# A change to a kernel

A Trainium2 kernel in Tile. Each change is traced through the code before it is run; then its result is given, and at the end why.

## The reference

~~~python
import numpy as np
import jax
import jax.numpy as jnp
def _softmax(x, axis=-1):
    return jax.nn.softmax(x, axis=axis)
def _gelu(x):
    return jax.nn.gelu(x, approximate=True)
def _silu(x):
    return jax.nn.silu(x)
def _sigmoid(x):
    return jax.nn.sigmoid(x)
def _layernorm(x, axis=-1, eps=1e-05):
    m = jnp.mean(x, axis=axis, keepdims=True)
    v = jnp.var(x, axis=axis, keepdims=True)
    return (x - m) / jnp.sqrt(v + eps)
def _scatter_add(tgt, idx, src, axis=0):
    return tgt.at[idx].add(src)
def _segment_sum(src, seg, n):
    return jax.ops.segment_sum(src, seg, n)
kernel_name = 'mk_gnn_ffn_d1_gnn_r8_dfbb2b'
def setup_inputs(seed: int=0):
    np.random.seed(seed)
    _w = jnp.asarray
    def _rec_inputs():
        import jax
        import jax.numpy as jnp
        _gk = jax.random.key(seed)
        x = -0.0003713 + 1 * jax.random.normal(jax.random.fold_in(_gk, 1), (6250, 256), jnp.float32)
        src = jax.random.randint(jax.random.fold_in(_gk, 2), (100000,), 0, 6250, jnp.int32)
        dst = jnp.minimum((6250 * jax.random.uniform(jax.random.fold_in(_gk, 3), (100000,)) ** 2.0).astype(jnp.int32), 49999)
        _o = jnp.argsort(dst, stable=True)
        src = src[_o]
        dst = dst[_o]
        return (x, src, dst)
    x, src, dst = _rec_inputs()
    def _L0_gnn_setup():
        import jax, jax.numpy as jnp
        import numpy as np
        N, IN_CH, HEADS, OUT_CH, E = (6250, 256, 4, 64, 100000)
        key = jax.random.key(seed)
        k1, k2, k3, k4, k5 = jax.random.split(key, 5)
        x = jax.random.normal(k1, (N, IN_CH), dtype=jnp.float32)
        edge_index = jax.random.randint(k2, (2, E), 0, N, dtype=jnp.int64)
        bw = float(np.sqrt(6.0 / (IN_CH + HEADS * OUT_CH)))
        ba = float(np.sqrt(6.0 / (HEADS + OUT_CH)))
        weight = jax.random.uniform(k3, (IN_CH, HEADS * OUT_CH), jnp.float32, -bw, bw)
        attn_l = jax.random.uniform(k4, (HEADS, OUT_CH), jnp.float32, -ba, ba)
        attn_r = jax.random.uniform(k5, (HEADS, OUT_CH), jnp.float32, -ba, ba)
        return {'x': x, 'edge_index': edge_index, 'weight': weight, 'attn_l': attn_l, 'attn_r': attn_r}
    _L0_gnn_all = _L0_gnn_setup()
    _L0_gnn_in = {k: v for k, v in _L0_gnn_all.items() if k in ('weight', 'attn_l', 'attn_r')}
    del _L0_gnn_all
    def _L0_ffn_setup():
        import jax, jax.numpy as jnp
        import numpy as np
        NUM_EXPERTS = 8
        TOP_K = 2
        B, S, D = (8, 1024, 256)
        def _moe(tokens, router_w, w1, b1, w2, b2):
            N = tokens.shape[0]
            E = router_w.shape[0]
            logits = tokens.astype(jnp.float32) @ router_w.astype(jnp.float32).T
            probs = jax.nn.softmax(logits, axis=-1)
            rw, re = jax.lax.top_k(probs, TOP_K)
            if TOP_K > 1:
                rw = rw / jnp.maximum(rw.sum(-1, keepdims=True), 1e-12)
            rw = rw.astype(tokens.dtype)
            combine = jnp.zeros((N, E), tokens.dtype).at[jnp.arange(N)[:, None], re].set(rw)
            out = tokens
            for e in range(E):
                h = jax.nn.gelu(tokens @ w1[e] + b1[e], approximate=False)
                y = h @ w2[e] + b2[e]
                out = out + combine[:, e:e + 1] * y
            return out
        key = jax.random.key(seed)
        ks = jax.random.split(key, 4)
        scale = 1.0 / np.sqrt(D).astype(np.float32)
        return {'input_embeddings': jax.random.normal(ks[0], (B, S, D), jnp.float32), 'router_w': jax.random.normal(ks[1], (NUM_EXPERTS, D), jnp.float32) * scale, 'w1': jax.random.normal(ks[2], (NUM_EXPERTS, D, D), jnp.float32) * scale, 'b1': jnp.zeros((NUM_EXPERTS, D), jnp.float32), 'w2': jax.random.normal(ks[3], (NUM_EXPERTS, D, D), jnp.float32) * scale, 'b2': jnp.zeros((NUM_EXPERTS, D), jnp.float32)}
    _L0_ffn_all = _L0_ffn_setup()
    _L0_ffn_in = {k: v for k, v in _L0_ffn_all.items() if k in ('router_w', 'w1', 'b1', 'w2', 'b2')}
    del _L0_ffn_all
    return {'x': x, 'src': src, 'dst': dst, 'L0_gnn_weight': _L0_gnn_in['weight'], 'L0_gnn_attn_l': _L0_gnn_in['attn_l'], 'L0_gnn_attn_r': _L0_gnn_in['attn_r'], 'L0_ffn_router_w': _L0_ffn_in['router_w'], 'L0_ffn_w1': _L0_ffn_in['w1'], 'L0_ffn_b1': _L0_ffn_in['b1'], 'L0_ffn_w2': _L0_ffn_in['w2'], 'L0_ffn_b2': _L0_ffn_in['b2']}
def reference(x, src, dst, L0_gnn_weight, L0_gnn_attn_l, L0_gnn_attn_r, L0_ffn_router_w, L0_ffn_w1, L0_ffn_b1, L0_ffn_w2, L0_ffn_b2):
    import jax
    import jax.numpy as jnp
    def _L0_gnn_ref(x, edge_index, weight, attn_l, attn_r):
        import jax, jax.numpy as jnp
        import numpy as np
        N, IN_CH, HEADS, OUT_CH, E = (6250, 256, 4, 64, 100000)
        heads, out_ch = attn_l.shape
        n = x.shape[0]
        xt = jnp.matmul(x, weight).reshape(-1, heads, out_ch)
        row, col = (edge_index[0], edge_index[1])
        alpha_l = jnp.einsum('ehd,hd->eh', xt[row], attn_l)
        alpha_r = jnp.einsum('ehd,hd->eh', xt[col], attn_r)
        alpha = jax.nn.softmax(jax.nn.leaky_relu(alpha_l + alpha_r, 0.01), axis=1)
        tmp = jnp.einsum('nh,nhd->nd', alpha[:n], xt[col[:n]])
        out = jnp.broadcast_to(tmp[:, None, :], (n, heads, out_ch))
        return out.reshape(n, heads * out_ch)
    def _L0_ffn_ref(input_embeddings, router_w, w1, b1, w2, b2):
        import jax, jax.numpy as jnp
        import numpy as np
        NUM_EXPERTS = 8
        TOP_K = 2
        B, S, D = (8, 1024, 256)
        def _moe(tokens, router_w, w1, b1, w2, b2):
            N = tokens.shape[0]
            E = router_w.shape[0]
            logits = tokens.astype(jnp.float32) @ router_w.astype(jnp.float32).T
            probs = jax.nn.softmax(logits, axis=-1)
            rw, re = jax.lax.top_k(probs, TOP_K)
            if TOP_K > 1:
                rw = rw / jnp.maximum(rw.sum(-1, keepdims=True), 1e-12)
            rw = rw.astype(tokens.dtype)
            combine = jnp.zeros((N, E), tokens.dtype).at[jnp.arange(N)[:, None], re].set(rw)
            out = tokens
            for e in range(E):
                h = jax.nn.gelu(tokens @ w1[e] + b1[e], approximate=False)
                y = h @ w2[e] + b2[e]
                out = out + combine[:, e:e + 1] * y
            return out
        b, s, d = input_embeddings.shape
        tokens = input_embeddings.reshape(b * s, d)
        return _moe(tokens, router_w, w1, b1, w2, b2).reshape(b, s, d)
    edge_index = jnp.stack([src, dst])
    x = x + _L0_gnn_ref(_layernorm(x, axis=-1), edge_index, L0_gnn_weight, L0_gnn_attn_l, L0_gnn_attn_r)
    x = x + _L0_ffn_ref(_layernorm(x, axis=-1)[None], L0_ffn_router_w, L0_ffn_w1, L0_ffn_b1, L0_ffn_w2, L0_ffn_b2)[0]
    return x
_drawn_inputs = setup_inputs
def setup_inputs(seed=0):
    import zlib
    import numpy as np
    out = dict(_drawn_inputs(seed))
    spreads = {'L0_ffn_b1': (0.0, 0.353), 'L0_ffn_b2': (0.0, 0.1)}
    factors = {}
    for name, (base, spread) in spreads.items():
        noise = np.random.default_rng([zlib.crc32(name.encode()), seed]).standard_normal(out[name].shape)
        drawn = base * np.exp(spread * noise) if base else spread * noise
        out[name] = jnp.asarray(drawn.astype(out[name].dtype))
    for name, factor in factors.items():
        out[name] = (out[name] * factor).astype(out[name].dtype)
    return out
~~~

## The kernel

This version passes the check below. Parts that the changes do not touch are left out, as marked.

~~~python
from contextlib import ExitStack
import concourse.bass as bass
import concourse.tile as tile
from concourse import mybir
from concourse.masks import make_identity
from concourse._compat import with_exitstack
from concourse.ap import dram_disjoint_views
FP = mybir.dt.float32
BF = mybir.dt.bfloat16
I32 = mybir.dt.int32
AF = mybir.ActivationFunctionType
ALU = mybir.AluOpType
AX = mybir.AxisListType
PSUM = bass.MemoryType.PSUM
DRAM = bass.MemoryType.DRAM
EPS = 1e-5
@with_exitstack
def kernel_body(
    ctx: ExitStack,
    tc: tile.TileContext,
    x: bass.AP,
    src: bass.AP,
    dst: bass.AP,
    weight: bass.AP,
    attn_l: bass.AP,
    attn_r: bass.AP,
    router_w: bass.AP,
    w1: bass.AP,
    b1: bass.AP,
    w2: bass.AP,
    b2: bass.AP,
    out: bass.AP,
):
    nc = tc.nc
    N, D = x.shape
    H, OC = attn_l.shape
    NE, _, F = w1.shape
    P = 128
    NT = -(-N // P)
    LAST = N - (NT - 1) * P
    GROUPS = [(0, 10), (10, 10), (20, 9), (29, 10), (39, 10)]
    NG = len(GROUPS)
    GT = max(n for _, n in GROUPS)
    DC = D // 128
    FC = F // 128
    HD = H * OC
    PATH = []
    for a in range(NE - 1):
        later = list(range(a + 1, NE))
        first = PATH[-1][1] if PATH and PATH[-1][1] > a else later[0]
        later.remove(first)
        PATH += [(a, b) for b in [first, *later]]
# ... lines 53 to 59 stand in the diff
    MEAN = AR + H
    C = MEAN + 1
    U = D
    ONE = U + OC
    TWO = ONE + NE
    LOG = TWO + NE
# ... lines 66 to 73 stand in the diff
    ps = ctx.enter_context(tc.tile_pool(name="ps", bufs=2, space=PSUM))
    dram = ctx.enter_context(tc.tile_pool(name="dram", bufs=1, space=DRAM))
    ctx.enter_context(tc.manual_schedule())
    def wide(v, n):
        return v.rearrange("p (t k) -> p t k", k=1).to_broadcast([v.shape[0], v.shape[1], n])
    def long(v, n):
# ... lines 80 to 85 stand in the diff
    b2_all = big[:, FC * NE * D : (FC + 1) * NE * D]
    b1_cols = const.tile([128, NE, FC], FP, name="b1_cols")
    count_up = const.tile([128, 128], FP, name="count_up")
    number = const.tile([128, 1], FP, name="number")
    ident = const.tile([128, 128], FP, name="ident")
    ident_b = const.tile([128, 128], BF, name="ident_b")
    held_by = const.tile([TS, NS], I32, name="held_by")
    dst_sb = held.tile([P, NT], I32, name="dst_sb")
    xs = [held.tile([P, n, R], FP, name=f"x{g}") for g, (_, n) in enumerate(GROUPS)]
    w_sb = held.tile([128, DC, C], FP, name="w_sb")
    QUARTER = 32
    own = held.tile([128, DC, QUARTER], FP, name="own")
    al_sb = held.tile([P, 3, H, NT], BF, name="al_sb")
    own_r = held.tile([P, NT, NE], FP, name="own_r")
    huge_b = held.tile([128, 128], BF, name="huge_b")
    ones_b = held.tile([128, 128], BF, name="ones_b")
    before_b = held.tile([P, P], BF, name="before_b")
    order = held.tile([P, NE], FP, name="order")
    pairs = held.tile([P, NPAIR], FP, name="pairs")
    member = held.tile([NS, NE, NPAIR], FP, name="member")
    minus_half = held.tile([P, GT], FP, name="minus_half")
    half_c = const.tile([P, 2], FP, name="half_c")
    eps_c = held.tile([P, 1], FP, name="eps_c")
# ... lines 109 to 118 stand in the diff
    assert NT <= BIG + NOWN + min(NOWN, GROUPS[0][1])
    xd_own = held.tile([P, NOWN * D], FP, name="xd_own")
    def xd(t):
        k, of = (t - NOWN, big) if NOWN <= t < NOWN + BIG else (t % (NOWN + BIG), xd_own)
        return of[:, k * D : (k + 1) * D]
    def x_of(t):
        g = max(k for k in range(NG) if GROUPS[k][0] <= t)
        return xs[g][:, t - GROUPS[g][0], :D]
    work = early.enter_context(tc.tile_pool(name="work", bufs=2))
    small = early.enter_context(tc.tile_pool(name="small", bufs=2))
    def tiny(name, n, bufs=2):
        return small.tile([P, n], FP, name=name, bufs=bufs, tag=name)
    setup = ctx.enter_context(ExitStack())
    first_pool = setup.enter_context(tc.tile_pool(name="setup", bufs=1))
    raw = first_pool.tile([128, DC, HD], FP, name="raw")
    rows = first_pool.tile([NE, D], FP, name="rows")
    att = first_pool.tile([2 * H, OC], FP, name="att")
    edges = [first_pool.tile([NT, P], I32, name=name) for name in ("dst_rows", "src_rows")]
    whole = (NT - 1) * P
    for of in edges:
        nc.vector.memset(of, 0)
    g_last, n_last = GROUPS[-1]
    nc.vector.memset(xs[-1][96:, n_last - 1, :D], 0.0)
    x_v = x[0:whole, :].rearrange("(t p) d -> p t d", p=P)
    for of, e in zip(edges, (dst, src)):
        nc.sync.dma_start(of[: NT - 1, :], e[0:whole].rearrange("(t p) -> t p", p=P))
        nc.sync.dma_start(of[NT - 1 :, :LAST], e[whole:N].rearrange("(t p) -> t p", t=1))
        if e is dst:
            nc.sync.dma_start(xs[0][:, :4, :D], x_v[:, :4, :])
    nc.scalar.dma_start(raw, weight.rearrange("(c p) f -> p c f", p=128))
    nc.scalar.dma_start(rows, router_w)
    for k, a in enumerate((attn_r, attn_l)):
        nc.scalar.dma_start(att[k * H : (k + 1) * H, :], a)
    for g, (t0, n) in enumerate(GROUPS):
        for k in range(0, n, 4):
            m = min(4, NT - 1 - t0 - k, n - k)
            if m > 0 and t0 + k > 0:
                nc.sync.dma_start(xs[g][:, k : k + m, :D], x_v[:, t0 + k : t0 + k + m, :])
    for p0, p1 in ((0, 96), (96, LAST)):
        nc.sync.dma_start(xs[-1][p0:p1, n_last - 1, :D], x[whole + p0 : whole + p1, :])
    for of, pattern, k in ((count_up, [[1, 128]], 0), (number, [[0, 1]], 1)):
        nc.gpsimd.iota(
            of, pattern=pattern, base=0, channel_multiplier=k,
# ... lines 162 to 183 left out
    def turn(of, t0, n):
        blocks = []
        for c in range(DC):
            pt = ps.tile([128, n * P], FP, name="pt", tag="t")
# ... lines 188 to 195 left out
    PARTS = [(0, 12), (12, 12), (24, 12), (36, 13)]
    OWN = [
# ... lines 198 to 250 left out
    for c in range(DC):
        for k in range(H // 2):
            pt = ps.tile([128, 128], FP, name="pt", tag="t")
# ... lines 254 to 267 left out
    for k, (op, by) in enumerate(
        ((ALU.bitwise_and, P - 1), (ALU.logical_shift_right, P.bit_length() - 1))
    ):
        part = edges[0] if k else first_pool.tile([NT, P], I32, name="src_part")
# ... lines 272 to 313 left out
        for k, to in enumerate((member, other)):
# ... lines 315 to 330 left out
    def source_statistics(q):
        t0, n = PARTS[q]
# ... lines 333 to 345 left out
    def back(k):
        q, t0, n = OWN[k]
# ... lines 348 to 354 left out
    def source_end(q):
        t0, n = PARTS[q]
# ... lines 357 to 360 left out
        pa, at = pas.pop(q), slice(t0, t0 + n)
# ... lines 362 to 370 left out
    def root(to, of):
        nc.gpsimd.tensor_scalar(of, of, EPS, None, ALU.add)
        nc.gpsimd.tensor_tensor(to, of, minus_half[:, : of.shape[1]], ALU.pow)
    pxss, sqs, rstd_ds = {}, {}, {}
    def features(g, i, blocks, k):
# ... lines 376 to 382 left out
            pxss[g] = work.tile([P, GROUPS[g][1], C], FP, name="pxs")
            sqs[g] = tiny("sq", GROUPS[g][1], 3)
        pxs = pxss[g]
        nc.scalar.copy(pxs[:, i, :], px)
        junk = work.tile([P, D], FP, name="junk", bufs=1)
        nc.scalar.activation(
            junk, xd(GROUPS[g][0] + i), AF.Square, bias=pxs[:, i, MEAN:], scale=ROOT_D,
            accum_out=sqs[g][:, i : i + 1],
# ... lines 391 to 395 left out
    def look_up(g, i, n):
        if i == 0:
            ags[g] = small.tile([P, GROUPS[g][1], H], FP, name="ag", tag="ag")
        pl = ps.tile([P, n, H, NT], FP, name="pl", tag="m")
        for k in range(n):
            t = GROUPS[g][0] + i + k
            for part in range(3):
                nc.tensor.matmul(
                    pl[:, k, :, :], high_1[:, t * P : (t + 1) * P],
                    al_sb[:, part, :, :], start=(part == 0), stop=False,
                )
            nc.tensor.matmul(
                pl[:, k, :, :], huge_b,
                low_0[:, t : t + 1, :].to_broadcast([P, H, NT]), start=False, stop=True,
            )
        return lambda: nc.vector.tensor_reduce(ags[g][:, i : i + n, :], pl, AX.X, ALU.max)
    exs = {}
    def attend_1(g):
        n = GROUPS[g][1]
        z = small.tile([P, n, H], FP, name="z")
        nc.vector.tensor_tensor(
            z, pxss[g][:, :, AR : AR + H], wide(rstd_ds[g], H), ALU.mult
        )
        nc.vector.tensor_tensor(z, z, ags.pop(g), ALU.add)
        lr = small.tile([P, n, H], FP, name="lr")
        nc.vector.scalar_tensor_tensor(lr, z, 0.01, z, op0=ALU.mult, op1=ALU.max)
        m = tiny("m", n)
        nc.vector.tensor_reduce(m, lr, AX.X, ALU.max)
        nc.vector.tensor_tensor(lr, lr, wide(m, H), ALU.subtract)
        exs[g] = lr
    def exponents(g):
        lr, n = exs[g], GROUPS[g][1]
        ex = small.tile([P, n, H], FP, name="ex")
        nc.scalar.activation(ex, lr, AF.Exp)
        exs[g] = ex
    def attend_2(g):
        ex, n = exs.pop(g), GROUPS[g][1]
        s = tiny("s", n)
        nc.vector.tensor_reduce(s, ex, AX.X, ALU.add)
        nc.vector.reciprocal(s, s)
        nc.vector.tensor_tensor(s, s, rstd_ds.pop(g), ALU.mult)
        alpha = small.tile([P, n, H], FP, name="alpha")
        nc.vector.tensor_tensor(alpha, ex, wide(s, H), ALU.mult)
        exs[g] = alpha
    def attend_3(g, i, n):
        at = slice(i, i + n)
        v = pxss[g][:, at, :AR].rearrange("p t (h k) -> p t h k", k=HB)
        nc.vector.tensor_tensor(
            v, v,
            exs[g][:, at, :].rearrange("p t (h k) -> p t h k", k=1)
            .to_broadcast([P, n, H, HB]), ALU.mult,
        )
        nc.vector.tensor_tensor(v[:, :, 0:2, :], v[:, :, 0:2, :], v[:, :, 2:4, :], ALU.add)
        nc.vector.tensor_tensor(
            xs[g][:, at, U : U + HB], v[:, :, 0, :], v[:, :, 1, :], ALU.add
        )
    table = dram.tile([NT * P, R], FP, name="table")
    table_v = table.rearrange("(t p) r -> p t r", p=P)
    ranks = {}
    def route(g):
        row, at, n = xs[g], group(g), GROUPS[g][1]
        def first_of(v, name, one):
            e = small.tile([P, n, NE], FP, name="eq")
            nc.vector.scalar_tensor_tensor(
                e, v, 0.0, long(order, n), op0=ALU.is_ge, op1=ALU.mult
            )
            f = tiny(f"{name}f", n)
            nc.vector.tensor_reduce(f, e, AX.X, ALU.max)
            nc.vector.tensor_tensor(one, long(order, n), wide(f, NE), ALU.is_equal)
            return f
        logits = small.tile([P, n, NE], FP, name="logits")
        one1 = row[:, :, ONE : ONE + NE]
        nc.vector.tensor_tensor(logits, own_r[:, at, :], one1, ALU.add)
        m1 = tiny("m1", n)
        nc.vector.tensor_reduce(m1, logits, AX.X, ALU.max)
        nc.vector.tensor_tensor(logits, logits, wide(m1, NE), ALU.subtract)
        yield
        f1 = first_of(logits, "a", one1)
        yield
        rest = small.tile([P, n, NE], FP, name="rest")
        nc.vector.scalar_tensor_tensor(
            rest, one1, -3e38, logits, op0=ALU.mult, op1=ALU.add
        )
        nc.vector.tensor_reduce(row[:, :, LOG], rest, AX.X, ALU.max)
        nc.vector.tensor_tensor(
            rest, rest, row[:, :, LOG:].to_broadcast([P, n, NE]), ALU.subtract
# ... lines 482 to 500 stand in the diff
            pk[:, 1:, :], ones_b, mine[:, 0:1, :].to_broadcast([P, n, NPAIR]),
            start=True, stop=False,
        )
        nc.tensor.matmul(pk[:, 1:n, :], before_b, mine[:, 1:, :], start=False, stop=False)
        for i in range(1, n):
            nc.tensor.matmul(
                pk[:, i + 1 :, :], ones_b, mine[:, i : i + 1, :].to_broadcast([P, n - i, NPAIR]),
                start=False, stop=(i == n - 1),
# ... lines 509 to 524 stand in the diff
    pace = held.tile([P, 1], FP, name="pace")
    def paced(t, n, of):
        nc.gpsimd.tensor_copy(pace[: of.shape[0]], of)
        for i in range(t, min(t + n, NT)):
            gather(i)
    fillers = {
        1: weights_columns,
        2: pair_tables,
        7: lambda: nc.vector.tensor_tensor(
            low_0[:, :NT, :], long(count_up[:, :NT], NT), wide(low, NT), ALU.not_equal
        ),
        8: lambda: nc.vector.tensor_scalar(
            high_1[:, : NT * P], high_1[:, : NT * P], number, None, ALU.is_equal
        ),
    }
    FEATURES = [
        (g, b, min(4, n - b)) for g, (_, n) in enumerate(GROUPS) for b in range(0, n, 4)
    ]
    def turn_features(k):
        g, b, n = FEATURES[k]
        return turn(xd, GROUPS[g][0] + b, n)
    source_statistics(0)
    for k, (q, t0, n) in enumerate(OWN):
        after = turn(x_of, *OWN[k + 1][1:]) if k + 1 < len(OWN) else turn_features(0)
# ... lines 549 to 564 left out
    def load_experts():
        for c in range(FC):
            nc.sync.dma_start(
                b1_cols[:, :, c : c + 1],
                b1[:, c * 128 : (c + 1) * 128].rearrange("e (p o) -> p e o", o=1),
            )
        for c in range(FC):
            nc.sync.dma_start(
                we2[:, c, :].rearrange("p (e f) -> p e f", f=D),
                w2[:, c * 128 : (c + 1) * 128, :].rearrange("e p f -> p e f"),
            )
    def load_biases():
        nc.sync.dma_start(
            b2_all, bass.AP(tensor=b2.tensor, offset=b2.offset, ap=[[0, 128], [1, NE * D]])
        )
# ... lines 580 to 595 stand in the diff
            pending.pop(0)()
    def tasks(g):
        n = GROUPS[g][1]
        at = {i: [] for i in range(n)}
        def put(i, what):
            at[min(i, n - 1)].append(what)
        if g >= 1:
            f = g - 1
            m = GROUPS[f][1]
            put(1, lambda: attend_1(f))
            put(2, lambda: exponents(f))
            put(2, lambda: attend_2(f))
            for i in range(0, m, 3):
                put(3 + i // 3, lambda i=i: attend_3(f, i, min(3, m - i)))
            steps = route(f)
            for i in range(5):
                put(7 + i // 2, lambda: next(steps))
        if g >= 2:
            f2 = g - 2
            put(1, lambda: rank(f2))
# ... lines 616 to 623 stand in the diff
        if b == 0:
            at = tasks(g)
        after = None
        for j in range(n):
            i = b + j
            features(g, i, blocks, j)
            t = GROUPS[g][0] + i
            if t % 2 == 0 and t + AHEAD < NT:
                paced(t + AHEAD, 2, pxss[g][:, i, :1])
            if j == 0 and k + 1 < len(FEATURES):
# ... lines 634 to 636 left out
                pending.append(look_up(g, i - 1, 2))
            elif i == GROUPS[g][1] - 1:
                pending.append(look_up(g, i, 1))
            if i == GROUPS[g][1] - 1:
                feature_root(g)
                if g == 2:
                    counting()
            for what in at[i]:
                what()
        blocks = after
# ... lines 647 to 655 stand in the diff
    steps = route(z)
    for _ in steps:
        pass
    rank(z)
    ranked(z)
    def keep_on(n):
# ... lines 662 to 669 stand in the diff
    starts = held.tile([P, NPAIR], FP, name="starts")
# ... lines 671 to 703 stand in the diff
                to[:, :, at], steps_b[:, :k, :n], long(of[:, at], k), ALU.is_equal
            )
        nc.vector.tensor_scalar(
            by[:, 0, :, at], of_slice[:, :, at], number, None, ALU.mult
        )
# ... lines 709 to 717 stand in the diff
        nc.vector.tensor_scalar(
            edge[:, k : k + 1], number[:NS], float(TS), float(k * TS), ALU.mult, ALU.add
        )
    has = small.tile([NS, NPAIR], FP, name="has", bufs=1)
    nc.vector.tensor_scalar(has, ends[:NS], edge[:, 0:1], None, ALU.is_gt)
    nc.vector.scalar_tensor_tensor(
        has, starts[:NS], edge[:, 1:2], has, op0=ALU.is_lt, op1=ALU.mult
    )
    nc.vector.scalar_tensor_tensor(
        has, count[:NS], 0.0, has, op0=ALU.is_gt, op1=ALU.mult
    )
    nc.vector.tensor_tensor(member, member, long(has, NE), ALU.mult)
    takes = small.tile([NS, NE], FP, name="takes", bufs=1)
    nc.vector.tensor_reduce(takes, member, AX.X, ALU.max)
    upto = small.tile([NS, NE], FP, name="upto", bufs=1)
    nc.vector.tensor_tensor_scan(upto, takes, takes, zero[:NS], op0=ALU.add, op1=ALU.bypass)
    every = small.tile([NS, 1], BF, name="every", bufs=1)
    nc.vector.tensor_copy(every, upto[:, NE - 1 :])
    pu = ps.tile([NS, 1], FP, name="pu", tag="r")
    nc.tensor.matmul(pu, before_b[:NS, :NS], every, start=True, stop=True)
    fields = small.tile([NS, 2, NE], BF, name="fields", bufs=1)
    nc.vector.tensor_scalar(
        fields[:, 0, :], number[:NS].to_broadcast([NS, NE]), -float(NS - 1), None, ALU.add
    )
    nc.vector.tensor_scalar(fields[:, 1, :], count_up[:NS, :NE], -float(NE), None, ALU.add)
    unit = small.tile([NS, NE], FP, name="unit", bufs=1)
    nc.vector.tensor_scalar(unit, upto, pu, float(2 * NU - 1), ALU.add, ALU.add)
    nc.vector.scalar_tensor_tensor(
        unit, takes, -2.0 * NU, unit, op0=ALU.mult, op1=ALU.add
    )
    is_unit = work.tile([NS, NE, NU], BF, name="is_unit", tag="tT", bufs=4)
    nc.vector.tensor_tensor(
        is_unit, long(count_up[:NS, :NU], NE), wide(unit, NU), ALU.is_equal
    )
    tile_of = small.tile([TS, NS], FP, name="tile_of", bufs=1)
    nc.vector.tensor_copy(tile_of, pi[:, 1, :])
    nc.vector.scalar_tensor_tensor(
        held_by, tile_of, float(P), pi[:, 0, :], op0=ALU.mult, op1=ALU.add
    )
    xrs, toks, norms, w1s, hids = ({} for _ in range(5))
    TOGETHER = [(0, 1)] + [(s, min(2, NS - s)) for s in range(1, NS, 2)]
    def fetch(k):
        s0, n = TOGETHER[k]
        xr = const.tile([TS, 2, R], FP, name="xr", bufs=XR)
        for i in range(n):
            nc.gpsimd.indirect_dma_start(
                out=xr[:, i, :], out_offset=None, in_=table[:, :],
                in_offset=bass.IndirectOffsetOnAxis(
                    ap=held_by[:, s0 + i : s0 + i + 1], axis=0
                ),
            )
        xrs[k] = xr
    XR = 4
    for k in range(3):
        fetch(k)
    pf = ps.tile([1, 2, NU], FP, name="pf2", tag="r")
    for k in range(2):
        for e in range(NE):
            nc.tensor.matmul(
# ... lines 777 to 783 stand in the diff
    nc.vector.tensor_scalar(which[:, 2, :], which[:, 1, :], float(NE - 1), None, ALU.min)
    for_act = const.tile([1, NU], I32, name="for_act")
    nc.vector.tensor_copy(for_act, which[:, 2, :])
    for_pe = const.tile([1, NU, 2], I32, name="for_pe")
    for_dve = const.tile([1, NU, 3], I32, name="for_dve")
    for k, of in ((0, 0), (1, 2)):
        nc.vector.tensor_scalar(for_pe[:, :, k], which[:, of, :], float(D), None, ALU.mult)
    nc.vector.tensor_copy(for_dve[:, :, 0:2], for_pe)
    nc.vector.scalar_tensor_tensor(
        for_dve[:, :, 2], which[:, 0, :], float(NE + 1), which[:, 1, :],
        op0=ALU.mult, op1=ALU.add,
    )
    early.close()
    late = ctx.enter_context(tc.tile_pool(name="late", bufs=3))
    tokT = late.tile([128, NS * D], FP, name="tokT", bufs=1)
# ... lines 799 to 805 stand in the diff
    at_act, at_pe, at_dve, at_sp = {}, {}, {}, {}
    def last(s):
        return min(2 * s + 1 + NPAIR - 1, NU - 1)
    def low_slice(u):
        return min(s for s in range(NS) if last(s) >= u)
    def norm(k):
        s0, n = TOGETHER[k]
        xr = xrs[k]
        xv = xr[:, :n, :D].rearrange("p s (h d) -> p s h d", d=OC)
        nc.vector.tensor_tensor(
            xv, xv,
            xr[:, :n, U : U + OC].rearrange("p s (h d) -> p s h d", h=1)
            .to_broadcast([TS, n, H, OC]),
            ALU.add,
        )
        yield
        stats = late.tile([TS, 2, 6], FP, name="stats2")
        mv = late.tile([TS, 2, 2], FP, name="mv2")
        for i in range(n):
            nc.vector.bn_stats(stats[:, i, :], xr[:, i, :D])
        for i in range(n):
            nc.vector.bn_aggr(mv[:, i, :], stats[:, i, :])
        nm = late.tile([TS, 5, 2], FP, name="nm")
        scale, bias, more, second, log = (nm[:, i, :n] for i in range(5))
        nc.gpsimd.tensor_scalar(mv[:, :n, 1], mv[:, :n, 1], EPS, None, ALU.add)
        nc.gpsimd.tensor_tensor(scale, mv[:, :n, 1], half_c[:, :n], ALU.pow)
        yield
        nc.vector.tensor_tensor(log, scale, xr[:, :n, LOG], ALU.mult)
        nc.vector.scalar_tensor_tensor(
            bias, mv[:, :n, 0], -1.0, scale, op0=ALU.mult, op1=ALU.mult
        )
        nc.vector.tensor_scalar(more, scale, 1.0, None, ALU.add)
        tok = late.tile([TS, 2, D], FP, name="tok")
        for i in range(2):
            if i < n:
                nc.scalar.activation(
                    tok[:, i, :], xr[:, i, :D], AF.Identity, bias=bias[:, i : i + 1],
                    scale=scale[:, i : i + 1],
# ... lines 844 to 846 left out
        nc.scalar.activation(second, log, AF.Tanh, scale=0.5)
        for i in range(2):
            if i < n:
                s = s0 + i
                nc.scalar.activation(
                    acc[:, s * D : (s + 1) * D], xr[:, i, :D], AF.Identity,
                    bias=bias[:, i : i + 1], scale=more[:, i : i + 1],
# ... lines 854 to 856 left out
        nc.vector.tensor_tensor(
            xr[:, :n, TWO : TWO + NE], xr[:, :n, TWO : TWO + NE],
# ... lines 859 to 861 left out
        for i in range(n):
            to = (s0 + i) * (NE + 1)
# ... lines 864 to 868 left out
    def turn_slice(s):
        tok = toks.pop(s)
        pt = ps.tile([128, DC, TS], FP, name="pt2", tag="t")
# ... lines 872 to 876 left out
    def name_units(u):
        n = min(LOADS, NU - u)
        why = "sums of at most one entry each"
        for engine, of, to, k in (
            (ENGINES.SP, for_act[0:1, u : u + n], at_sp, 4),
            (ENGINES.Activation, for_act[0:1, u : u + n], at_act, 1),
            (ENGINES.PE, for_pe[0:1, u : u + n, :].rearrange("o u k -> o (u k)"), at_pe, 2),
            (ENGINES.DVE, for_dve[0:1, u : u + n, :].rearrange("o u k -> o (u k)"), at_dve, 3),
        ):
            _, vals = nc.values_load_multi_w_load_instructions(
                of, engines=[engine], min_val=0, max_val=NS * D,
                skip_runtime_bounds_check_because=why,
            )
            if k == 4:
                for i in range(n):
                    to[u + i] = nc.s_assert_within(vals[i], 0, NE - 1, skip_runtime_bounds_check_because=why)
                continue
            for i in range(n):
                a, b = low_slice(u + i), min((u + i) // 2, NS - 1)
                bounds = {
                    1: [(0, NE - 1)],
                    2: [(a * D, b * D), (0, (NE - 1) * D)],
                    3: [
                        (a * D, b * D), (0, (NE - 1) * D),
# ... lines 901 to 903 left out
                to[u + i] = [
# ... lines 905 to 909 left out
    def fill(u):
        w = late.tile([128, DC * F], FP, name="w", bufs=6)
        nc.sync.dma_start(
            w.rearrange("p (c f) -> p c f", f=F),
            w1_v[bass.ds(at_sp[u], 1), :, :, :].rearrange("o p c f -> (o p) c f"),
        )
        w1s[u] = w
    def first(u):
        w = w1s.pop(u)
        ph = ps.tile([128, FC, TS], FP, name="ph", tag="m")
        rows_at = at_pe[u][0]
        for j in range(FC):
            for c in range(DC):
                nc.tensor.matmul(
                    ph[:, j, :], w[:, c * F + j * 128 : c * F + (j + 1) * 128],
                    tokT[:, bass.ds(rows_at + c * TS, TS)],
                    start=(c == 0), stop=(c == DC - 1),
                )
        hid = late.tile([128, FC, TS], FP, name="hid", bufs=LAG + 2)
        for j in range(FC):
            nc.scalar.activation(
                hid[:, j, :], ph[:, j, :], AF.Gelu, bias=b1_cols[:, :, j][:, bass.ds(at_act[u][0], 1)]
            )
        hids[u] = hid
    def second(u):
        hid = hids.pop(u)
        py = ps.tile([TS, D], FP, name="py", tag="px")
        for j in range(FC):
            nc.tensor.matmul(
                py, hid[:, j, :], we2[:, j, bass.ds(at_pe[u][1], D)],
                start=(j == 0), stop=(j == FC - 1),
            )
        to = acc[:, bass.ds(at_dve[u][0], D)]
        share = shares[:, bass.ds(at_dve[u][2], 1)]
# ... lines 944 to 950 stand in the diff
            in_=acc[:n, s * D : (s + 1) * D], in_offset=None,
        )
    LAG = 2
    name_units(0)
    for u in range(4):
        fill(u)
    norms = [norm(k) for k in range(2)]
    def go_on(k, n):
        for _ in range(n):
            next(norms[k], None)
    go_on(0, 3)
    go_on(1, 2)
    turn_slice(0)
# ... lines 964 to 1010 left out
    for i, (shape, dtype) in enumerate(_OUTS):
# ... lines 1012 to 1018 left out
~~~

## The check

Each version is built for the chip and then run in the instruction-level simulator with its race detector on. The run must end, and the outputs must be finite and agree with the reference within bounds. A version can fail by a data race, a semaphore race, a deadlock, NaN or inf, wrong values, a read of memory that it has not written, or a refusal by the build. The simulator fills memory that was never written with NaN and refuses most reads of bytes that still belong to an earlier tile. Tile gives a tile its slot at its first write; tiles of one tag take their slots in the order in which the code first writes them, while other ready work may be reordered; a deadlock over slots is found when the kernel is built. The race detector takes semaphore waits and drains, with what follows from them, as order. Queue order serves between TensorE's matmuls and transposes, except in the row-tile case below; on another engine it does not order a compute instruction's write after an earlier compute instruction's read, whatever the distance. It also counts as data races, when nothing orders them, two engines on one PSUM bank and 32-partition quadrant, reads included; two matmuls from different row tiles of one tiling mode into one bank and quadrant; and two Pool instructions in which different Q7 cores both read or both write the same 16 partitions, the cores being counted from each operand's start partition. A wait on an engine's compute instruction covers its earlier compute instructions. Most reads of SBUF or PSUM bytes last written under another tensor's name are refused, padding included.

## Change 1, to the kernel above

~~~diff
--- before.py
+++ after.py
@@ -53,7 +53,9 @@
     assert all(set(p) & set(q) for p, q in zip(PATH, PATH[1:]))
     NPAIR = len(PATH)
     TS = 128
-    NS = -(-N // TS)
+    ND = 2
+    NTS = NT - ND
+    NS = -(-(N - ND * P) // TS)
     NU = 2 * NS + NPAIR - 1
     HB = OC + NE
     AR = H * HB
@@ -66,8 +68,9 @@
     R = LOG + 1
     HUGE = 2.0**127
     ROOT_D = D**-0.5
-    assert sum(n for _, n in GROUPS) == NT == NS and HD == D and F == D and NE == 8
+    assert sum(n for _, n in GROUPS) == NT and NTS == NS and NTS % 2 == 1 and HD == D and F == D and NE == 8
     assert 96 <= LAST < P
+    out_parts = dram_disjoint_views(out, NS + 1)
     const = ctx.enter_context(tc.tile_pool(name="const", bufs=1))
     early = ctx.enter_context(ExitStack())
     held = early.enter_context(tc.tile_pool(name="held", bufs=1))
@@ -80,6 +83,8 @@
         return v.rearrange("p (t k) -> p t k", t=1).to_broadcast([v.shape[0], n, v.shape[1]])
     def group(g):
         return slice(GROUPS[g][0], sum(GROUPS[g]))
+    def sorted_of(g):
+        return slice(max(GROUPS[g][0] - ND, 0), sum(GROUPS[g]) - ND)
     BIG = 31
     big = const.tile([128, BIG * D], FP, name="big")
     we2 = big[:, : FC * NE * D].rearrange("p (c k) -> p c k", c=FC)
@@ -109,10 +114,11 @@
     zero = held.tile([P, 1], FP, name="zero")
     valid = held.tile([P, 1], FP, name="valid")
     counts = held.tile([P, NG + 1, NPAIR], FP, name="counts")
-    mine_all = held.tile([P, NT, NPAIR], BF, name="mine_all")
-    rank_all = held.tile([P, NT], FP, name="rank_all")
+    mine_all = held.tile([P, NTS, NPAIR], BF, name="mine_all")
+    rank_all = held.tile([P, NTS], FP, name="rank_all")
     outside = held.tile([P, 1], FP, name="outside")
     NTE = NT + NT % 2
+    NTO = NTS + NTS % 2
     high_1 = held.tile([P, NTE * P], BF, name="high_1")
     low_0 = held.tile([P, NTE, NT], BF, name="low_0")
     NOWN = 9
@@ -482,19 +488,23 @@
         )
         yield
         f2 = first_of(rest, "b", row[:, :, TWO : TWO + NE])
-        nc.sync.dma_start(table_v[:, at, :], row)
+        k = ND if g == 0 else 0
+        nc.sync.dma_start(table_v[:, at.start + k : at.stop, :], row[:, k:, :])
         yield
         pair = tiny("pair", n)
         nc.vector.tensor_tensor(pair, f1, f2, ALU.add)
-        mine = mine_all[:, at, :]
-        nc.vector.tensor_tensor(mine, long(pairs, n), wide(pair, NPAIR), ALU.is_equal)
+        mine = mine_all[:, sorted_of(g), :]
+        nc.vector.tensor_tensor(
+            mine, long(pairs, n - k), wide(pair[:, k:], NPAIR), ALU.is_equal
+        )
         if g == NG - 1:
             nc.vector.tensor_scalar(
                 mine[:, n - 1, :], mine[:, n - 1, :], valid, None, ALU.mult
             )
         yield
     def rank(g):
-        n, mine = GROUPS[g][1], mine_all[:, group(g), :]
+        mine = mine_all[:, sorted_of(g), :]
+        n = mine.shape[1]
         pk = ps.tile([P, n + 1, NPAIR], FP, name="rank", tag="r")
         nc.tensor.matmul(pk[:, 0, :], before_b, mine[:, 0, :], start=True, stop=True)
         nc.tensor.matmul(
@@ -509,16 +519,17 @@
             )
         ranks[g] = pk
     def ranked(g):
-        n, pk = GROUPS[g][1], ranks.pop(g)
+        pk = ranks.pop(g)
+        n = pk.shape[1] - 1
         nc.vector.tensor_tensor(
             counts[:, g + 1, :], counts[:, g, :], pk[:, n, :], ALU.add
         )
         mr = small.tile([P, n, NPAIR], FP, name="mr", tag="mr", bufs=1)
-        nc.vector.tensor_tensor(mr, pk[:, :n, :], mine_all[:, group(g), :], ALU.mult)
-        nc.vector.tensor_reduce(rank_all[:, group(g)], mr, AX.X, ALU.add)
+        nc.vector.tensor_tensor(mr, pk[:, :n, :], mine_all[:, sorted_of(g), :], ALU.mult)
+        nc.vector.tensor_reduce(rank_all[:, sorted_of(g)], mr, AX.X, ALU.add)
         if g == NG - 1:
             nc.vector.tensor_tensor(
-                rank_all[:, NT - 1 :], rank_all[:, NT - 1 :], outside, ALU.add
+                rank_all[:, NTS - 1 :], rank_all[:, NTS - 1 :], outside, ALU.add
             )
     AHEAD = 20
     OWN_FROM = len(OWN) - AHEAD // 2
@@ -580,16 +591,146 @@
     mid = early.enter_context(tc.tile_pool(name="mid", bufs=2))
     CUT = 26
     steps_b = mid.tile([P, TS, CUT], BF, name="steps_b", bufs=1)
-    count_b = mid.tile([P, NTE], BF, name="count_b", bufs=1)
+    count_b = mid.tile([P, NTO], BF, name="count_b", bufs=1)
     def counting():
         nc.gpsimd.iota(
             steps_b, pattern=[[1, TS], [0, CUT]], base=0, channel_multiplier=0,
             allow_small_or_imprecise_dtypes=True,
         )
         nc.gpsimd.iota(
-            count_b, pattern=[[1, NTE]], base=0, channel_multiplier=0,
+            count_b, pattern=[[1, NTO]], base=ND, channel_multiplier=0,
             allow_small_or_imprecise_dtypes=True,
         )
+    UNSORTED = [(d, e) for d in range(ND) for e in range(NE)]
+    spare = [big[:, k * D : (k + 1) * D] for k in range((FC + 1) * NE, BIG)]
+    d_acc, d_tok, d_y = spare[:ND], spare[ND : 2 * ND], spare[2 * ND :][:3]
+    d_nm = mid.tile([P, 8, ND], FP, name="d_nm", bufs=1)
+    d_sum, d_mean, d_var, d_scale, d_bias, d_more, d_log, d_second = (
+        d_nm[:, i, :] for i in range(8)
+    )
+    d_share = mid.tile([P, ND, NE], FP, name="d_share", bufs=1)
+    d_row = xs[0]
+    w1_parts = {}
+    d_of = {}
+    def load_unsorted(k):
+        e0, e1 = ((0, 6), (6, NE))[k]
+        of = held.tile([128, (12, 11)[k] * D], FP, name=f"unsorted{k}", tag=f"x{k + 1}")
+        for e in range(e0, e1):
+            w1_parts[e] = of[:, (e - e0) * DC * F : (e - e0 + 1) * DC * F]
+            nc.sync.dma_start(
+                w1_parts[e].rearrange("p (c f) -> p c f", f=F),
+                w1[e : e + 1, :, :].rearrange("o (c p) f -> p (o c) f", p=128),
+            )
+        if k:
+            at = 2 * DC * F
+            d_of["tokT"] = of[:, at : at + ND * D]
+            at += ND * D
+            d_of["hid"] = [of[:, at + i * D : at + (i + 1) * D] for i in range(3)]
+            at += 3 * D
+            d_of["b2"] = of[:NE, at : at + D]
+            d_of["shareT"] = of[:NE, at + D : at + D + ND * P]
+            nc.sync.dma_start(d_of["b2"], b2)
+    def complete():
+        for d in range(ND):
+            v = d_row[:, d, :D].rearrange("p (h k) -> p h k", k=OC)
+            nc.gpsimd.tensor_tensor(
+                v, v, d_row[:, d : d + 1, U : U + OC].to_broadcast([P, H, OC]), ALU.add
+            )
+    def sums():
+        for d in range(ND):
+            nc.scalar.activation(
+                d_y[0], d_row[:, d, :D], AF.Identity, accum_out=d_sum[:, d : d + 1]
+            )
+        nc.gpsimd.tensor_scalar(d_mean, d_sum, -1.0 / (ROOT_D * ROOT_D * ROOT_D), None, ALU.mult)
+    def squares():
+        for d in range(ND):
+            nc.scalar.activation(
+                d_y[0], d_row[:, d, :D], AF.Square, bias=d_mean[:, d : d + 1],
+                scale=1.0 / ROOT_D, accum_out=d_var[:, d : d + 1],
+            )
+        root(d_scale, d_var)
+        nc.gpsimd.tensor_scalar(d_mean, d_mean, ROOT_D, None, ALU.mult)
+        nc.gpsimd.tensor_tensor(d_bias, d_mean, d_scale, ALU.mult)
+        nc.gpsimd.tensor_scalar(d_more, d_scale, 1.0, None, ALU.add)
+        nc.gpsimd.tensor_tensor(d_log, d_scale, d_row[:, :ND, LOG], ALU.mult)
+        nc.gpsimd.tensor_tensor(
+            d_row[:, :ND, TWO : TWO + NE], d_row[:, :ND, TWO : TWO + NE],
+            d_row[:, :ND, ONE : ONE + NE], ALU.subtract,
+        )
+    def scaled():
+        for to, by in ((d_tok, d_scale), (d_acc, d_more)):
+            for d in range(ND):
+                nc.scalar.activation(
+                    to[d], d_row[:, d, :D], AF.Identity, bias=d_bias[:, d : d + 1],
+                    scale=by[:, d : d + 1],
+                )
+    def turn_unsorted():
+        for d in range(ND):
+            pt = ps.tile([128, DC, P], FP, name="pt4", tag="t")
+            for c in range(DC):
+                nc.tensor.transpose(pt[:, c, :], d_tok[d][:, c * 128 : (c + 1) * 128], ident)
+            nc.scalar.copy(
+                d_of["tokT"][:, d * D : (d + 1) * D].rearrange("p (c t) -> p c t", t=P), pt
+            )
+    def unsorted_shares():
+        nc.scalar.activation(d_second, d_log, AF.Tanh, scale=0.5)
+        nc.gpsimd.tensor_scalar(d_second, d_second, 0.5, 0.5, ALU.mult, ALU.add)
+        for d in range(ND):
+            nc.gpsimd.tensor_scalar(
+                d_share[:, d, :], d_row[:, d, TWO : TWO + NE], d_second[:, d : d + 1], None,
+                ALU.mult,
+            )
+        nc.gpsimd.tensor_tensor(d_share, d_share, d_row[:, :ND, ONE : ONE + NE], ALU.add)
+    def unsorted_first(k):
+        d, e = UNSORTED[k]
+        w, tokT = w1_parts[e], d_of["tokT"]
+        ph = ps.tile([128, FC, P], FP, name="ph4", tag="m")
+        for j in range(FC):
+            for c in range(DC):
+                nc.tensor.matmul(
+                    ph[:, j, :], w[:, c * F + j * 128 : c * F + (j + 1) * 128],
+                    tokT[:, (d * DC + c) * P : (d * DC + c + 1) * P],
+                    start=(c == 0), stop=(c == DC - 1),
+                )
+        hid = d_of["hid"][k % 3]
+        for j in range(FC):
+            nc.scalar.activation(
+                hid[:, j * P : (j + 1) * P], ph[:, j, :], AF.Gelu, bias=b1_cols[:, e, j : j + 1]
+            )
+    def add_to(d, k, py, scale):
+        y = d_y[k % 3]
+        nc.scalar.activation(y, py, AF.Identity, scale=scale)
+        nc.gpsimd.tensor_tensor(d_acc[d], d_acc[d], y, ALU.add)
+    def unsorted_second(k):
+        d, e = UNSORTED[k]
+        hid = d_of["hid"][k % 3]
+        py = ps.tile([P, D], FP, name="py4", tag="t")
+        for j in range(FC):
+            nc.tensor.matmul(
+                py, hid[:, j * P : (j + 1) * P], we2[:, j, e * D : (e + 1) * D],
+                start=(j == 0), stop=(j == FC - 1),
+            )
+        add_to(d, k, py, d_share[:, d, e : e + 1])
+    def unsorted_biases():
+        for d in range(ND):
+            pt = ps.tile([NE, P], FP, name="pt5", tag="t")
+            nc.tensor.transpose(pt, d_share[:, d, :], ident)
+            to = d_of["shareT"][:, d * P : (d + 1) * P]
+            nc.scalar.copy(to, pt)
+            py = ps.tile([P, D], FP, name="py5", tag="t")
+            nc.tensor.matmul(py, to, d_of["b2"], start=True, stop=True)
+            add_to(d, d, py, 1.0)
+    gone = [0]
+    def unsorted_units(n):
+        for k in range(gone[0], min(gone[0] + n, len(UNSORTED) + 1)):
+            if k < len(UNSORTED):
+                unsorted_first(k)
+            if k > 0:
+                unsorted_second(k - 1)
+        gone[0] += n
+        if gone[0] == len(UNSORTED) + 1:
+            for d in range(ND):
+                nc.sync.dma_start(out_parts[NS][d * P : (d + 1) * P, :], d_acc[d])
     pending = []
     def settle():
         while pending:
@@ -616,8 +757,12 @@
             put(2, lambda: ranked(f2))
         if g == 3:
             put(0, load_experts)
+            put(5, lambda: load_unsorted(0))
         if g == 4:
             put(0, load_biases)
+            put(1, lambda: load_unsorted(1))
+            for i, what in ((1, complete), (3, sums), (5, squares), (8, scaled)):
+                put(i, what)
         return at
     at = {}
     for k, (g, b, n) in enumerate(FEATURES):
@@ -647,9 +792,17 @@
     settle()
     z = NG - 1
     n = GROUPS[z][1]
+    turn_unsorted()
     attend_1(z)
     exponents(z)
+    warm = small.tile([P, 1], FP, name="warm", bufs=1)
+    nc.scalar.activation(warm, exs[z][:, 0, :1], AF.Gelu)
+    unsorted_shares()
+    unsorted_units(2)
     rank(z - 1)
+    unsorted_units(2)
+    unsorted_biases()
+    unsorted_units(3)
     ranked(z - 1)
     attend_2(z)
     attend_3(z, 0, n)
@@ -662,8 +815,7 @@
         pt = ps.tile([128, 4 * P], FP, name="pt3", tag="t")
         for _ in range(n):
             nc.tensor.matmul(pt, ident_b, long(ident_b, 4), start=True, stop=True)
-    warm = small.tile([P, 1], FP, name="warm", bufs=1)
-    nc.scalar.activation(warm, exs[z][:, 0, :1], AF.Gelu)
+    unsorted_units(4)
     count = counts[:, NG, :]
     ends = held.tile([P, NPAIR], FP, name="ends")
     nc.vector.tensor_tensor_scan(ends, count, count, zero, op0=ALU.add, op1=ALU.bypass)
@@ -671,33 +823,37 @@
     nc.vector.tensor_tensor(starts, ends, count, ALU.subtract)
     base = small.tile([P, NG, NPAIR], FP, name="base", bufs=1)
     nc.vector.tensor_tensor(base, counts[:, :NG, :], long(starts, NG), ALU.add)
-    ms = work.tile([P, NT, NPAIR], FP, name="ms", tag="pxs")
+    ms = work.tile([P, NTS, NPAIR], FP, name="ms", tag="pxs")
     for g in range(NG):
         nc.vector.tensor_tensor(
-            ms[:, group(g), :], mine_all[:, group(g), :],
-            base[:, g : g + 1, :].to_broadcast([P, GROUPS[g][1], NPAIR]), ALU.mult,
-        )
-    place = small.tile([P, NT], FP, name="place", bufs=1)
+            ms[:, sorted_of(g), :], mine_all[:, sorted_of(g), :],
+            base[:, g : g + 1, :].to_broadcast(
+                [P, sorted_of(g).stop - sorted_of(g).start, NPAIR]
+            ), ALU.mult,
+        )
+    place = small.tile([P, NTS], FP, name="place", bufs=1)
     nc.vector.tensor_reduce(place, ms, AX.X, ALU.add)
-    place_i = small.tile([P, NT], I32, name="place_i", bufs=1)
+    place_i = small.tile([P, NTS], I32, name="place_i", bufs=1)
     nc.vector.tensor_tensor(place_i, place, rank_all, ALU.add)
     parts = []
     for k, (op, by) in enumerate(
         ((ALU.logical_shift_right, TS.bit_length() - 1), (ALU.bitwise_and, TS - 1))
     ):
-        part_i = small.tile([P, NT], I32, name=f"part_i{k}", bufs=1)
+        part_i = small.tile([P, NTS], I32, name=f"part_i{k}", bufs=1)
         nc.vector.tensor_scalar(part_i, place_i, by, None, op)
-        part = small.tile([P, NTE], BF, name=f"part{k}", bufs=1)
-        if NTE > NT:
-            nc.vector.memset(part[:, NT:], -1.0)
-        nc.vector.tensor_copy(part[:, :NT], part_i)
+        part = small.tile([P, NTO], BF, name=f"part{k}", bufs=1)
+        if NTO > NTS:
+            nc.vector.memset(part[:, NTS:], -1.0)
+        nc.vector.tensor_copy(part[:, :NTS], part_i)
         parts.append(part)
     slice_b, lane_b = parts
     pi = ps.tile([TS, 2, NS], FP, name="pi", tag="px")
-    of_lane = held.tile([P, TS, NTE], BF, name="of_lane", tag="high_1")
-    of_slice = held.tile([P, NS, NTE], BF, name="of_slice", tag="low_0")
-    by = work.tile([P, 2, NS, NTE], BF, name="by", tag="pxs")
-    for t0, t1 in ((0, 10), (10, 24), (24, NTE)):
+    of_lane = held.tile([P, TS, NTO], BF, name="of_lane", tag="high_1")
+    of_slice = held.tile([P, NS, NTO], BF, name="of_slice", tag="low_0")
+    by = work.tile([P, 2, NS, NTO], BF, name="by", tag="pxs")
+    for t0, t1 in ((0, 10), (10, 24), (24, NTO)):
+        if t0 == 10:
+            unsorted_units(1)
         at, n = slice(t0, t1), t1 - t0
         for to, k, of in ((of_lane, TS, lane_b), (of_slice, NS, slice_b)):
             nc.vector.tensor_tensor(
@@ -709,9 +865,9 @@
         nc.vector.tensor_tensor(
             by[:, 1, :, at], of_slice[:, :, at], long(count_b[:, at], NS), ALU.mult
         )
-        for t in range(t0, min(t1, NT)):
+        for t in range(t0, min(t1, NTS)):
             nc.tensor.matmul(
-                pi, of_lane[:, :, t], by[:, :, :, t], start=(t == 0), stop=(t == NT - 1)
+                pi, of_lane[:, :, t], by[:, :, :, t], start=(t == 0), stop=(t == NTS - 1)
             )
     edge = small.tile([NS, 2], FP, name="edge", bufs=1)
     for k in range(2):
@@ -777,7 +933,8 @@
                 pf[:, k, :], fields[:, k, e : e + 1], is_unit[:, e, :],
                 start=(e == 0), stop=(e == NE - 1),
             )
-    keep_on(26)
+    unsorted_units(5)
+    keep_on(6)
     which = small.tile([1, 3, NU], FP, name="which", tag="mr", bufs=1)
     for k, n in enumerate((NS - 1, NE)):
         nc.vector.tensor_scalar(which[:, k, :], pf[:, k, :], float(n), None, ALU.add)
@@ -799,7 +956,7 @@
     acc = late.tile([128, NS * D], FP, name="acc", bufs=1)
     shares = late.tile([128, NS * (NE + 1)], FP, name="shares", bufs=1)
     nc.vector.memset(shares, 0.0)
-    ends_at = dram_disjoint_views(out, NS)
+    ends_at = out_parts[:NS]
     LOADS = 8
     w1_v = w1.rearrange('e (c p) f -> e p c f', p=128)
     ENGINES = mybir.EngineType
@@ -944,7 +1101,7 @@
         for y in (b2_all[:, bass.ds(at_dve[u][1], D)], py):
             nc.vector.scalar_tensor_tensor(to, y, share, to, op0=ALU.mult, op1=ALU.add)
     def finish(s):
-        n = min(TS, N - s * TS)
+        n = min(TS, N - ND * P - s * TS)
         nc.gpsimd.indirect_dma_start(
             out=ends_at[s][:, :],
             out_offset=bass.IndirectOffsetOnAxis(ap=held_by[:n, s : s + 1], axis=0),
~~~

### Trace

Step 1. Hunks in order.
- ND=2, NTS=47, NS=ceil(5994/128)=47; NU=2·47+27=121.
- Assert reworded; `out_parts` gives 48 views.
- `sorted_of(g)` added; `mine_all`, `rank_all` get 47 columns; NTO=48.
- `route`, `rank`, `ranked` skip tiles 0 and 1; the table DMA skips them too.
- `count_b` base becomes ND; new buffers: `spare` in `big`, `d_nm`, `d_share`, and tiles with tags `x1`, `x2`.
- New helpers handle tiles 0 and 1: row completion, statistics, scaling, transposes, experts, biases, store.
- `tasks` schedules loads in g=3 and g=4, and the four preparation steps in g=4.
- The tail interleaves `unsorted_units`; `warm` moves up; placement uses NTS/NTO; `finish` counts from N − 256.

Step 2. Column bookkeeping. `sorted_of(0)` = 0..8, then 8..18, 18..27, 27..37, 37..47. For g=0, k=2, so `mine` is 8 wide and `pair[:, k:]` is 8 wide. In `rank`, n=8 and PSUM holds 9·28 floats; for n=10 it is 11·28·4 = 1232 bytes, inside one 2 KiB bank. The last column, 46, is tile 48 and gets `valid` and `outside`. Tile numbers come from `base=ND`, so column 0 names tile 2. `finish(46)` has n = 5994 − 5888 = 106. These agree.

Step 3. Placement shapes. `ms` is 47·28·4 = 5264 bytes and `by` is 2·47·48·2 = 9024 bytes. The `pxs` slot is 10·293·4 = 11720 bytes (AR=288, MEAN=292, C=293). `of_lane` is 128·48 against the old 50·128, and `of_slice` is 47·48 against 50·49. All fit. The final matmul has stop at t=46, which the loop reaches through `min(48, 47)`.

Step 4. Do the spare pieces of `big` clash with gathered rows? Pieces 24..30 hold `xd(33)`..`xd(39)`. `d_acc` is 24 and 25, `d_tok` 26 and 27, `d_y` 28..30. The first write is in `sums` at g=4, i=3, to piece 28 (tile 37, group 3, already consumed). Piece 30 is tile 39, read by `features(4, 0, ...)`; its first new write is `add_to` in the tail. The writes follow the reads in code, and the dependency tracking orders them. The experts fill pieces 0..15 and `b2_all` 16..23. There is no overlap.

Step 5. Tags `x1` and `x2`. `xs[1]` is 10·337 = 3370 floats; the new tile needs 12·256 = 3072. `xs[2]` is 9·337 = 3033; the new one needs 2816. `route(1)` runs its last steps in g=2 and the load comes in g=3, i=5. `route(2)` ends in g=3, the second load in g=4, i=1. The table DMAs that free the slots precede the new loads in code order, so no slot cycle appears. Layout of the second tile: weights to 1024, `tokT` to 1536, `hid` to 2304, `b2` to 2560, `shareT` to 2816, which is exact.

Step 6. `complete` writes `d_row[:, d, :D]` for d=0,1 on Pool. The table DMA reads `row[:, 2:, :]`, which is disjoint. `U` was written by `attend_3(0)` in g=1. The broadcast [P,1,64] to [P,4,64] matches what `norm` does with `xr`. The row now holds x plus attention, as it should.

Step 7. Statistics. The printed constant is `ROOT_D = D**-0.5`, so 1/16. `features` uses `scale=ROOT_D` for Square, which gives sums of (x/16)², a mean over 256. `sums` computes `d_mean` = S · (−1/(1/16)³) = −4096·S, with S the row sum. The form needed for a variance with scale 1/16 is −S/4096. Does `squares` compensate?

Step 8. `squares` uses `scale=1.0 / ROOT_D` = 16 and bias −4096·S, so each term is (16x − 4096·S)². The Trainium skill's ScalarE page gives func(scale·in + bias), so nothing rescales it. A centred form with scale 16 needs bias −16·mean = −S/16; the code has 65536 times that. No compensation exists.

Step 9. Numbers. For a row with |S| about 16, 4096·S is about 65536, its square 4.3e9, summed over 256 about 1.1e12. `root` gives `d_scale` ≈ 1/(65536·|S|) ≈ 1e-6 instead of about 1. Then `d_mean` times ROOT_D is −256·S, and `d_bias` ≈ −256·S/(65536·|S|) = ∓1/256. The value needed is −mean·rstd. All of these are finite, and a positive argument plus EPS keeps `pow` from NaN.

Step 10. Consequence. `d_tok` is nearly the constant ∓0.004 rather than a normalized row. `d_acc` = x·(1 + 1e-6) ∓ 0.004, so the normalized residual of unit size is missing. `d_log` shrinks to nearly 0, so both shares come to nearly one half. The experts see wrong tokens. `unsorted_units` stores `d_acc` into rows 0..255 of `out`, and `finish` never names those rows. So 256 of 6250 rows are off by about one unit per element. No later line corrects them.

Step 11. Units. The calls are 2+2+3+4+1+5 = 17 = len(UNSORTED)+1, so the store is issued once, after the last `unsorted_second(15)`. `unsorted_biases` runs between and only adds. `hid` rotates over 3, with unit k−1 read after unit k is written. This is sound.

Step 12. Operand rules. Pool touches only SBUF: `py` is read by ScalarE into `y`, then Pool adds. `pt4`, `ph4`, `py4` and `pt5` fit one bank each, under existing tags. The output of `pt5` is [8,128], and the matmul contracts 8 rows on both operands. `b2` is loaded by DMA under the same tile. `warm` reads `exs[z]` after `exponents(z)`. No refusal shows.

Step 13. The store uses view 47 of `out`, rows 0..255; the scatters use views 0..46 and the tile numbers 2..48. The rows are disjoint, so declaring the views disjoint is true.

Step 14. Weighing. Scheduling, slots, spaces and placement close. The inverted use of `ROOT_D` in `sums` and `squares` acts on every schedule and yields finite but wrong rows for the first two tiles. The forecast is wrong values in the comparison. Some doubt stays only over how much the bounds tolerate in 4% of the rows and over unseen lines.

Verdict before the run: it gives wrong values (chance of passing: 4 in 100).

### Result

The version produced NaN or inf.

~~~text
NonfiniteError: table_252 has 7414 nan elements, 17.1875% of the runs that the gather moves
~~~

## Trying a fix

The message counts 7414 = 22·337 NaN elements, 22 whole table rows; 17.1875% is 22 of 128. The last slice places 106 nodes, so 22 lanes match nothing: `pi` sums to zero and `held_by` names row 0. The change's `table_v[:, at.start + k : at.stop, :]` no longer writes rows 0 to 255, so `fetch` gathers unwritten memory. Empty lanes need a written row. Raising `tile_of` to `ND` gives row 256 and alters no placed node, whose tile is at least 2; writing tile 0 back would undo part of the change. The NaN stopped the run before a second fault that steps 7 to 10 derive: `ROOT_D` is 1/16, but `sums` and `squares` use it as 16. All three uses must be inverted for tiles 0 and 1.

~~~diff
--- before.py
+++ after.py
@@ -642,13 +642,13 @@
                 d_y[0], d_row[:, d, :D], AF.Identity, accum_out=d_sum[:, d : d + 1]
             )
-        nc.gpsimd.tensor_scalar(d_mean, d_sum, -1.0 / (ROOT_D * ROOT_D * ROOT_D), None, ALU.mult)
+        nc.gpsimd.tensor_scalar(d_mean, d_sum, -ROOT_D * ROOT_D * ROOT_D, None, ALU.mult)
     def squares():
         for d in range(ND):
             nc.scalar.activation(
                 d_y[0], d_row[:, d, :D], AF.Square, bias=d_mean[:, d : d + 1],
-                scale=1.0 / ROOT_D, accum_out=d_var[:, d : d + 1],
+                scale=ROOT_D, accum_out=d_var[:, d : d + 1],
             )
         root(d_scale, d_var)
-        nc.gpsimd.tensor_scalar(d_mean, d_mean, ROOT_D, None, ALU.mult)
+        nc.gpsimd.tensor_scalar(d_mean, d_mean, 1.0 / ROOT_D, None, ALU.mult)
         nc.gpsimd.tensor_tensor(d_bias, d_mean, d_scale, ALU.mult)
         nc.gpsimd.tensor_scalar(d_more, d_scale, 1.0, None, ALU.add)
@@ -907,5 +907,5 @@
     )
     tile_of = small.tile([TS, NS], FP, name="tile_of", bufs=1)
-    nc.vector.tensor_copy(tile_of, pi[:, 1, :])
+    nc.vector.tensor_scalar(tile_of, pi[:, 1, :], float(ND), None, ALU.max)
     nc.vector.scalar_tensor_tensor(
         held_by, tile_of, float(P), pi[:, 0, :], op0=ALU.mult, op1=ALU.add
~~~

The 22 empty lanes now gather row 256, which is written, and `finish(46)` scatters only the first 106 lanes. The statistics become bias −S/4096 at scale 1/16, then −S/256, so the variance and `d_bias` take their normalized form. No tile, slot or instruction is added. The remaining risk is a race or wrong value later in the run that the early stop hid, such as in left-out scheduling lines; a pass is likely. Chance of passing: 84 in 100.

The patched version passed the check.

The run confirms the patched version in the simulator; it was not run on a chip. The `tile_of` maximum and the three `ROOT_D` edits passed together, but the `ROOT_D` edits touch neither `table` nor `held_by`, so the pass bears out the maximum; that the constants were wrong rests on the arithmetic of steps 7 to 10. The code issues `sums` and `squares` before `fetch`, so the NaN came before the comparison that would show the second fault, not before the fault itself. The lines that set `valid` and `outside` are left out, but the 22 NaN rows agree with 128 − 106, and with `base=ND` only a lane that matches nothing can name a tile below `ND`. The patch cures the read: empty lanes gather a written row, `finish` discards them, and no part of the change is given up.

## Why change 1 failed

A gather like this one reads every lane it is given, so an index that no match sets must still name a written row, or its lane be left out of the gather. Before the change `route(0)` wrote the default row. For the second fault, `AF.Square` on a scaled row needs as bias minus the mean times that same scale.

The NaN rule is the checker's. A chip would read stale DRAM bytes; whether they reach stored lanes is unclear, as the body of `turn_slice` is left out.

The trace in hindsight. Step 2 stopped short. It noted "column 0 names tile 2", computed n = 106 for `finish(46)` and ended with "These agree", but followed only the lanes that are stored. `fetch` passes `held_by[:, s0 + i : s0 + i + 1]` with all 128 lanes. An all-zero `pi` gives index 0 whatever the base. Step 13 is true of the stores and says nothing of the gather.

Steps 7 and 8 hold as a second fault, and the patched version rescales these constants. No run took that fault alone to the comparison, since the gather stopped the check earlier. Step 14 therefore named the wrong outcome, and its claim that placement closes is false.

To carry over. When a change stops writing some rows of a table that is gathered by computed indices, follow the lanes that match nothing: either their default index names a written row, or they are left out of the gather and of what reads its result.
